# Rebalanced start-up loads of the first head over three DMA queues, a finer-grained tail (projection, final add, stores), a direct transpose of the last head, and a new spacing of the token mixing

A Trainium2 kernel in raw Bass, reviewed for correctness before it was run.

## The reference

~~~python
import numpy as np
import jax
import jax.numpy as jnp
def _softmax(x, axis=-1):
    return jax.nn.softmax(x, axis=axis)
def _gelu(x):
    return jax.nn.gelu(x, approximate=True)
def _silu(x):
    return jax.nn.silu(x)
def _sigmoid(x):
    return jax.nn.sigmoid(x)
def _layernorm(x, axis=-1, eps=1e-05):
    m = jnp.mean(x, axis=axis, keepdims=True)
    v = jnp.var(x, axis=axis, keepdims=True)
    return (x - m) / jnp.sqrt(v + eps)
def _scatter_add(tgt, idx, src, axis=0):
    return tgt.at[idx].add(src)
def _segment_sum(src, seg, n):
    return jax.ops.segment_sum(src, seg, n)
kernel_name = 'mk_prb_d1_jaxref_r8_197b30'
def setup_inputs(seed: int=0):
    np.random.seed(seed)
    _w = jnp.asarray
    def _L0_attn_setup():
        import jax, jax.numpy as jnp
        import numpy as np
        import math
        HIDDEN = 128
        HEADS = 16
        HEAD_DIM = HIDDEN // HEADS
        key = jax.random.key(seed)
        ks = jax.random.split(key, 7)
        B, S = (2, 256)
        scale = 1.0 / math.sqrt(HIDDEN)
        return {'x': jax.random.normal(ks[0], (B, S, HIDDEN), dtype=jnp.float32), 'Wq': jax.random.normal(ks[1], (HIDDEN, HIDDEN), dtype=jnp.float32) * scale, 'Wk': jax.random.normal(ks[2], (HIDDEN, HIDDEN), dtype=jnp.float32) * scale, 'Wv': jax.random.normal(ks[3], (HIDDEN, HIDDEN), dtype=jnp.float32) * scale, 'Wo': jax.random.normal(ks[4], (HIDDEN, HIDDEN), dtype=jnp.float32) * scale, 'quantum_phase': jax.random.normal(ks[5], (HEADS, HEAD_DIM), dtype=jnp.float32), 'quantum_amplitude': jnp.ones((HEADS, HEAD_DIM), dtype=jnp.float32)}
    _L0_attn_in = _L0_attn_setup()
    def _L0_ffn_setup():
        import jax, jax.numpy as jnp
        import numpy as np
        TOP_K = 2
        key = jax.random.key(seed)
        k1, k2, k3, k4 = jax.random.split(key, 4)
        B, S, H, F, E = (2, 256, 128, 352, 8)
        hidden_states = jax.random.normal(k1, (B, S, H), dtype=jnp.float32)
        wqkv = jax.random.normal(k2, (3 * E, H), dtype=jnp.float32) * 0.02
        w1 = jax.random.normal(k3, (E, 2 * F, H), dtype=jnp.float32) * 0.02
        w2 = jax.random.normal(k4, (E, H, F), dtype=jnp.float32) * 0.02
        return {'hidden_states': hidden_states, 'wqkv': wqkv, 'w1': w1, 'w2': w2}
    _L0_ffn_in = _L0_ffn_setup()
    _d = {'L0_attn_x': _L0_attn_in['x'], 'L0_attn_Wq': _L0_attn_in['Wq'], 'L0_attn_Wk': _L0_attn_in['Wk'], 'L0_attn_Wv': _L0_attn_in['Wv'], 'L0_attn_Wo': _L0_attn_in['Wo'], 'L0_attn_quantum_phase': _L0_attn_in['quantum_phase'], 'L0_attn_quantum_amplitude': _L0_attn_in['quantum_amplitude'], 'L0_ffn_wqkv': _L0_ffn_in['wqkv'], 'L0_ffn_w1': _L0_ffn_in['w1'], 'L0_ffn_w2': _L0_ffn_in['w2']}
    _x0 = _d['L0_attn_x']
    _d['L0_attn_x'] = jax.random.normal(jax.random.fold_in(jax.random.key(seed), 1), (1, 2048, 128), dtype=_x0.dtype)
    del _x0
    return _d
def reference(L0_attn_x, L0_attn_Wq, L0_attn_Wk, L0_attn_Wv, L0_attn_Wo, L0_attn_quantum_phase, L0_attn_quantum_amplitude, L0_ffn_wqkv, L0_ffn_w1, L0_ffn_w2):
    def _L0_attn_ref(x, Wq, Wk, Wv, Wo, quantum_phase, quantum_amplitude):
        import jax, jax.numpy as jnp
        import numpy as np
        import math
        HIDDEN = 128
        HEADS = 16
        HEAD_DIM = HIDDEN // HEADS
        B, S, d = x.shape
        H, D = (HEADS, HEAD_DIM)
        mod = (jnp.cos(quantum_phase) * quantum_amplitude)[None, :, None, :]
        def proj(W):
            return (x @ W).reshape(B, S, H, D).transpose(0, 2, 1, 3)
        q = proj(Wq) * mod
        k = proj(Wk) * mod
        v = proj(Wv) * mod
        scores = jnp.einsum('bhid,bhjd->bhij', q, k) / math.sqrt(D)
        idx = jnp.arange(S, dtype=jnp.float32)
        cos_mat = jnp.cos(2.0 * math.pi * (idx[:, None] - idx[None, :]) / S)
        scores = scores * cos_mat
        w = jax.nn.softmax(scores, axis=-1)
        w = (w + jnp.roll(w, 1, axis=-1)) / math.sqrt(2.0)
        out = jnp.einsum('bhij,bhjd->bhid', w, v)
        out = out.transpose(0, 2, 1, 3).reshape(B, S, d)
        return out @ Wo
    def _L0_ffn_ref(hidden_states, wqkv, w1, w2):
        import jax, jax.numpy as jnp
        import numpy as np
        TOP_K = 2
        b, s, h = hidden_states.shape
        E = w1.shape[0]
        mixed = hidden_states @ wqkv.T
        q, k, v = jnp.split(mixed, 3, axis=-1)
        q = q.astype(jnp.float32)
        k = k.astype(jnp.float32)
        v = v.astype(jnp.float32)
        attn = jax.nn.softmax(q[..., :, None] * k[..., None, :], axis=-1)
        logits = jnp.einsum('bsej,bsj->bse', attn, v).reshape(-1, E)
        top_logits, idx = jax.lax.top_k(logits, TOP_K)
        scores = jax.nn.softmax(top_logits.astype(jnp.float32), axis=-1).astype(hidden_states.dtype)
        N = b * s
        x = hidden_states.reshape(N, h)
        token_ids = jnp.repeat(jnp.arange(N), TOP_K)
        expert_ids = idx.reshape(-1)
        x_rep = x[token_ids]
        out = jnp.zeros_like(x_rep)
        for e in range(E):
            h1 = x_rep @ w1[e].T
            a, g = jnp.split(h1, 2, axis=-1)
            he = jax.nn.silu(a) * g @ w2[e].T
            out = out + jnp.where((expert_ids == e)[:, None], he, jnp.zeros((), out.dtype))
        out = out * scores.reshape(-1, 1)
        combined = out.reshape(N, TOP_K, h).sum(axis=1)
        return combined.reshape(b, s, h)
    x = L0_attn_x
    xn = _layernorm(x, axis=-1)
    x = x + _L0_attn_ref(xn, L0_attn_Wq, L0_attn_Wk, L0_attn_Wv, L0_attn_Wo, L0_attn_quantum_phase, L0_attn_quantum_amplitude) + _L0_ffn_ref(xn, L0_ffn_wqkv, L0_ffn_w1, L0_ffn_w2)
    return x
_drawn_inputs = setup_inputs
def setup_inputs(seed=0):
    import zlib
    import numpy as np
    out = dict(_drawn_inputs(seed))
    spreads = {'L0_attn_quantum_amplitude': (1.0, 0.6)}
    factors = {'L0_attn_Wq': 3.564,
     'L0_attn_Wk': 3.18,
     'L0_attn_quantum_phase': 3.175,
     'L0_ffn_wqkv': 8.0,
     'L0_ffn_w1': 8.0,
     'L0_ffn_w2': 8.0}
    for name, (base, spread) in spreads.items():
        noise = np.random.default_rng([zlib.crc32(name.encode()), seed]).standard_normal(out[name].shape)
        drawn = base * np.exp(spread * noise) if base else spread * noise
        out[name] = jnp.asarray(drawn.astype(out[name].dtype))
    for name, factor in factors.items():
        out[name] = (out[name] * factor).astype(out[name].dtype)
    return out
~~~

## The kernel before

This version passed the check below.

Parts that the change does not touch are left out, as marked.

~~~python
from contextlib import ExitStack
import numpy as np
import concourse.bass as bass
from concourse import mybir
F32 = mybir.dt.float32
BF16 = mybir.dt.bfloat16
F16 = mybir.dt.float16
ALU = mybir.AluOpType
ACT = mybir.ActivationFunctionType
AX = mybir.AxisListType.X
P = 128
S = 2048
DM = 128
H = 16
D = 8
E = 8
F = 352
NT = S // P
CW = 512
NC = S // CW
FCH = [(0, 128), (128, 128), (256, 96)]
NF = len(FCH)
TILES = (2 * S + E * (P - 1)) // P
GROUP = 4
GROUPS = -(-TILES // GROUP)
ROW_PAIRS = -(-TILES // 2)
FP = NF * P
WITH_PLACE = DM + 4
ROWS = 2 * D
KQ = 1 + 3 * ROWS
HALF = S // 2
GROUP_TILES = 2
GROUPS_A_ROUND = 3
RING = GROUP_TILES * GROUPS_A_ROUND
PROBS = 3 * RING
PER_HEAD = NT * NC
SCORE_TILES = H * PER_HEAD
QUADS = PER_HEAD // NC
HALVES = 2
HW = CW // HALVES
SCORE_GROUPS = SCORE_TILES // GROUP_TILES
ROUNDS = -(-SCORE_TILES // RING)
SIDE_BANK = 6
V_BANKS = (7, 5)
FIRST_BANKS = (4, SIDE_BANK)
O_BANK = 7
EXACT = 2
PLAIN = H - EXACT
JOBS = EXACT * NT * 2
PAIR_EXP_AT = 2
TOP_EXP_AT = 8
RANK_AT = 8
GATES_AT = 9
SECOND_AT = 21
ORDER_AT = 10
EXACT_LOADS_AT = 22
JOBS_AT = 25
EXPERTS_AT = 45
JOBS_BESIDE = 32
JOBS_BEFORE = JOBS - JOBS_BESIDE
TWO_JOBS = JOBS_BEFORE - (EXPERTS_AT - JOBS_AT)
ROWS_AT = EXPERTS_AT - 2
SCATTER_AT = 11
ROUNDS_A_TILE = 3
TURN_AT = EXPERTS_AT + ROUNDS_A_TILE * JOBS_BESIDE
LATE_AT = 11
LATE = 2 * (16 - 12)
ROTATIONS = 12 + LATE
LAST_TURNS = 10
PARTS_AT = (14, 19)
SQUARES_AT = (16, 20)
STAGE_AT = 26
MIXED_FIRST = (6, 4)
FIRST_LOADS = 14
FIRST_NORMALISED = 12
HALF_HEADS = H // 2
EARLY = HALF_HEADS - EXACT
EXACT_AT = TURN_AT + 1
ADD_AT = 12
ISQ8 = float(1.0 / np.sqrt(D))
TWO_PI = 2.0 * np.pi
PI_A = 6.28125
PI_B = float(np.float32(2.0 ** -20 * np.floor((TWO_PI - PI_A) * 2.0 ** 20)))
PI_C = float(TWO_PI - PI_A - PI_B)
ROUND = 12582912.0
PI_DOWN = 3.1415925
LOWEST = -3.0e38
EPS = 1e-5
PROJ_BANKS = (2, 3, 0, 1, 2, 3, 0, 1, 2, 3, 0, 1)
SUM_BANKS = (4, 6, 5, 0)
SPREAD = 4.3
ROOT_GUESS = float(0x5F3759DF)
ROOT_STEPS = 2
LEAST = float(np.exp(-62.0))
MOST = 1e33
ONES = 3
STAGES = 4
OPERAND = 64.0
SHIFT_STEP = 2048.0
TO_SHIFT = OPERAND * OPERAND / SHIFT_STEP
ABOVE = 30.0 / ISQ8 * TO_SHIFT
def build(nc, x, Wq, Wk, Wv, Wo, phase, amp, wqkv, w1, w2, ident_in, desc_in, cs_in, sel_in, tri_in, below_in, count_in, heads_in, earlier_in, of_head_in, places_in, out):
    scratch = nc.dram_tensor("qk_parts", [2, H, 2, ROWS, S], F16, kind="Internal").ap()
    shift_rows = nc.dram_tensor("shift_rows", [H, S], F16, kind="Internal").ap()
    kept_x = nc.dram_tensor("kept_x", [P, S], F32, kind="Internal").ap()
    whole = nc.dram_tensor("whole_qk", [2, H, ROWS, S], F32, kind="Internal").ap()
    slots_x = nc.dram_tensor("slots_x", [GROUPS * GROUP * P, WITH_PLACE], F32, kind="Internal").ap()
    results = nc.dram_tensor("results", [2 * S + TILES * P, DM], F32, kind="Internal").ap()
# ... lines 109 to 112 left out
    with ExitStack() as ctx:
        def sb(name, shape, dt):
            return ctx.enter_context(nc.sbuf_tensor(name, shape, dt))
        def sem(name):
            return ctx.enter_context(nc.semaphore(name))
# ... lines 118 to 224 left out
        ps = ctx.enter_context(nc.psum_tensor("ps", [P, 8, CW], F32))
# ... lines 226 to 248 left out
        xgT_ready, a_ready, g_ready, gate_ready, a_taken = (
            sem(n) for n in ("xgT_ready", "a_ready", "g_ready", "gate_ready", "a_taken"))
        hidT_ready, y_ready, y_copied, y_added = (
            sem(n) for n in ("hidT_ready", "y_ready", "y_copied", "y_added"))
        staged_ld = [sem(f"staged_ld{i}") for i in range(STAGES)]
        aug_ld = [sem(f"aug_ld{i}") for i in range(2)]
        first_ld = sem("first_ld")
        exact_ld, exact_shift_ld = sem("exact_ld"), sem("exact_shift_ld")
        score_ready, exp_done, pv_done, vh_ready = (sem(n) for n in ("score_ready", "exp_done", "pv_done", "vh_ready"))
        m_ready, m_reduced, mx_ready, mxT_ready, exact_shift_ready = (
            sem(n) for n in ("m_ready", "m_reduced", "mx_ready", "mxT_ready", "exact_shift_ready"))
        o_copied, o_turned, rden_ready, attn_ready = (sem(n) for n in ("o_copied", "o_turned", "rden_ready", "attn_ready"))
        whole_ld, whole_wr, whole_cs, whole_x_ld = (sem(n) for n in ("whole_ld", "whole_wr", "whole_cs", "whole_x_ld"))
        w_proj, w_rot, w_rows, w_max, w_taken, w_mx, w_mxT, w_shift, w_shift_ld = (
            sem(n) for n in ("w_proj", "w_rot", "w_rows", "w_max", "w_taken", "w_mx", "w_mxT", "w_shift", "w_shift_ld"))
        w_score, w_exp, w_pv, w_out, w_turned, w_rden, w_head = (
            sem(n) for n in ("w_score", "w_exp", "w_pv", "w_out", "w_turned", "w_rden", "w_head"))
        at_ps, at_ready, fin_ps, fin_ready, out_wr, wo_ready = (
            sem(n) for n in ("at_ps", "at_ready", "fin_ps", "fin_ready", "out_wr", "wo_ready"))
        block = ctx.enter_context(nc.Block())
        def after(eng, signal, value):
            if not (isinstance(value, int) and value <= 0):
                eng.wait_ge(signal, value)
        def first_of(g):
            return GROUP_TILES * g
# ... lines 274 to 323 left out
        def quads_in(pieces):
            return [u // HALVES for u in pieces if u % HALVES == HALVES - 1]
        def groups_of_round(r):
            return range(GROUPS_A_ROUND * r, min(GROUPS_A_ROUND * (r + 1), SCORE_GROUPS))
        def load_operands(eng, h, q, k, half, loaded):
            def one(ap):
                return ap.rearrange("o a r n -> (o a r) n")
            at = 64 * half
            cols = slice(HALF * half, HALF * half + HALF)
            eng.dma_start(q[at + 1:at + 1 + ROWS, :], one(scratch[0, bass.ds(h, 1), 0:1, :, :])).then_inc(loaded, 16)
            eng.dma_start(q[at + 1 + ROWS:at + KQ, :], one(scratch[0, bass.ds(h, 1), :, :, :])).then_inc(loaded, 16)
            eng.dma_start(k[at + 1:at + 1 + 2 * ROWS, :], one(scratch[1, bass.ds(h, 1), :, :, cols])).then_inc(loaded, 16)
            eng.dma_start(k[at + 1 + 2 * ROWS:at + KQ, :], one(scratch[1, bass.ds(h, 1), 0:1, :, cols])).then_inc(loaded, 16)
        def load_first(eng, part, which, halves):
            rows = parts[0:P:ROWS // 2, which, part, :]
            for half in halves:
                to = (qa[0], ka[:, 0, :])[which]
                cols = (slice(0, S), slice(HALF * half, HALF * half + HALF))[which]
                for block in (((0, 1), (2,)), ((0, 2), (1,)))[which][part]:
                    at = 64 * half + 1 + ROWS * block
                    eng.dma_start(to[at:at + ROWS, :], rows[:, cols]).then_inc(first_ld, 16)
        def load_first_shift(eng):
            eng.wait_ge(shift_ready, 1)
            for half in range(2):
                eng.dma_start(qa[0][64 * half:64 * half + 1, :].rearrange("o (t p) -> o t p", p=P),
                              shift[0:NT, 0, :]).then_inc(first_ld, 16)
        def run_again(eng):
            eng.wait_ge(again_ready, 1)
            return eng.If(eng.value_load(again[0:1, 0:1], min_val=0, max_val=H * S) != 0)
        @block.sync
        def _(sp):
            for i in range(4):
                sp.dma_start(acc[:, 4 * i:4 * i + 4, :], x_v[:, 4 * i:4 * i + 4, :]).then_inc(x_in[i], 16)
            sp.dma_start(ident[:], ident_in).then_inc(ident_ld, 16)
            sp.dma_start(desc[:], desc_in).then_inc(const_ld, 16)
# ... lines 359 to 368 left out
            for i in range(0, GROUPS * GROUP, 5):
                sp.dma_start(tiles_x[:, i:i + 5, :], vh[:].rearrange("p a t d -> p (a t d)")[:, 0:5 * WITH_PLACE]
                             .rearrange("p (n d) -> p n d", d=WITH_PLACE)).then_inc(zeros_wr, 16)
            def store_part(i, part):
                if part == 0:
                    sp.wait_ge(hi_ready, i + 1)
                else:
                    sp.wait_ge(parts_ready, i + 1)
                g, which = i // 2, i % 2
                sp.dma_start(scratch[which, 8 * g:8 * g + 8, part, :, :].rearrange("h r n -> r h n"),
                             parts[:, i, part, :]).then_inc(scratch_wr, 16)
            def load_shift(p, h, half):
                sp.dma_start(qa[p % 2][64 * half:64 * half + 1, :], shift_rows[bass.ds(h, 1), :]).then_inc(aug_ld[p % 2], 16)
            def load_head(p):
                sp.wait_ge(order_ready, 1 if p < EARLY else 2)
                sp.wait_ge(shift_wr, 16 if p < EARLY else 32)
                if p >= EARLY:
                    sp.wait_ge(scratch_wr, 8 * 16)
# ... lines 387 to 420 left out
                sp.dma_start(w1_of[k], w1[bass.ds(e, 1), :, :].rearrange("o p f -> (o p) f")).then_inc(staged_ld[k], 16)
                sp.dma_start(w2_of[k], w2[bass.ds(e, 1), :, :, :].rearrange("o p f h -> (o p) f h")).then_inc(staged_ld[k], 16)
            def store_shifts(g):
                sp.wait_ge(shift_ready, g + 1)
                sp.dma_start(shift_rows[HALF_HEADS * g:HALF_HEADS * g + HALF_HEADS, :].rearrange("h (t p) -> (h t) p", p=P),
                             shift[:, g, :]).then_inc(shift_wr, 16)
            store_part(0, 0)
            load_first(sp, 0, 0, range(2))
            store_part(1, 0)
            store_part(0, 1)
            load_first(sp, 1, 0, range(2))
            sp.wait_ge(rows_ready, 1)
            load_first(sp, 0, 1, range(2))
            store_part(1, 1)
            load_first_shift(sp)
            store_shifts(0)
            sp.wait_ge(scratch_wr, 4 * 16)
            load_head(1)
            sp.wait_ge(wrap_ready, 1)
            sp.wait_ge(xt_ready, NC)
            sp.dma_start(kept_x, xnT[:, 0:S]).then_inc(x_kept, 16)
            for r, _, _, _ in rounds():
# ... lines 443 to 453 left out
                if r == EXACT_LOADS_AT:
                    sp.wait_ge(scratch_wr, 8 * 16)
                    sp.wait_ge(rows_ready, 2)
                    sp.wait_ge(order_ready, 2)
                    for i in range(EXACT):
# ... lines 459 to 475 left out
            def attend_whole():
                sp.wait_ge(attn_ready, H)
                sp.dma_start(cs[:], cs_in).then_inc(whole_cs, 16)
                sp.wait_ge(fin_ready, 4)
                sp.dma_start(whole_x, kept_x).then_inc(whole_x_ld, 16)
                sp.wait_ge(w_rot, 16)
                for i in range(4):
                    g, which = i // 2, i % 2
                    for half in range(2):
                        sp.dma_start(whole[which, 8 * g:8 * g + 8, 8 * half:8 * half + 8, :].rearrange("h r n -> r h n"),
                                     whole_rotated[i][64 * half:64 * half + 64, :]).then_inc(whole_wr, 16)
                sp.wait_ge(whole_wr, 8 * 16)
                with sp.Fori(0, H) as h:
                    sp.wait_ge(w_head, h + 1)
                    for to, which in ((whole_q, 0), (whole_k, 1)):
                        sp.dma_start(to[1:1 + ROWS, :], whole[which, bass.ds(h, 1), :, :].rearrange("o r n -> (o r) n")).then_inc(whole_ld, 16)
                    sp.wait_ge(w_shift, h + 1)
                    sp.dma_start(whole_q[0:1, :].rearrange("o (t p) -> o t p", p=P), whole_shift[:]).then_inc(w_shift_ld, 16)
            with run_again(sp):
                attend_whole()
                sp.wait_ge(fin_ready, 8)
            for q in range(4):
                sp.wait_ge(fin_ready, q + 1)
                sp.dma_start(out_v[:, 4 * q:4 * q + 4, :], total[:, 4 * q:4 * q + 4, :]).then_inc(out_wr, 16)
            sp.wait_ge(out_wr, 4 * 16)
        @block.gpsimd
        def _(pool):
            nc.gpsimd.memset(vh[:], 0.0).then_inc(zeros_ready, 1)
            nc.gpsimd.memset(vaug[:], 1.0).then_inc(ones_ready, 1)
            nc.gpsimd.memset(ka[:], SHIFT_STEP).then_inc(rows_ready, 1)
            nc.gpsimd.memset(before_t[:], 0.0).then_inc(ones_ready, 1)
            nc.gpsimd.memset(ones[:], 1.0).then_inc(ones_ready, 1)
            pool.wait_ge(wmat_ld, 4 * 16)
            nc.gpsimd.tensor_tensor(squared_w[:], wmat[:, 0:2, :], wmat[:, 0:2, :], ALU.mult).then_inc(squared_ready, 1)
            for c in range(NC):
                if c < NC - 1:
                    pool.wait_ge(xt_ready, c + 2)
                else:
                    pool.wait_ge(wrap_ready, 1)
                nc.gpsimd.tensor_tensor(paired_x[:, CW * c:CW * c + CW], xnT[:, CW * c:CW * c + CW], xnT[:, CW * c + 1:CW * c + CW + 1],
                                        ALU.add).then_inc(paired_ready, 1)
            def first_values():
                nc.gpsimd.tensor_copy(vh[:, 0, :, 0:D + 1], vaug[:, 0, :, :]).then_inc(vh_ready, 1)
            def head_values(p):
                if p == EARLY:
                    pool.wait_ge(order_ready, 2)
                h = pool.value_load(head_order[0:1, p:p + 1], min_val=0, max_val=H - 1)
                nc.gpsimd.tensor_copy(vh[:, p % 2, :, 0:D + 1], vaug[:, bass.ds(h, 1), :, :].rearrange("p o t d -> p (o t) d")).then_inc(vh_ready, 1)
            def scatter_result(m):
                if m == 0:
                    pool.wait_ge(rows_of_ready, 1)
                pool.wait_ge(y_copied, m + 1)
                nc.gpsimd.indirect_dma_start(results, bass.IndirectOffsetOnAxis(ap=row_of[:, m:m + 1], axis=0),
                                             y[:, m % 4, :], None).then_inc(y_wr[m % 4], 16)
            pool.wait_ge(v_ready, 4)
            pool.wait_ge(ones_ready, ONES)
            pool.wait_ge(zeros_wr, GROUPS * GROUP // 5 * 16)
            first_values()
            pool.wait_ge(order_ready, 1)
            head_values(1)
            nc.gpsimd.memset(qe_store[:], 0.0).then_inc(rows_ready, 1)
            pool.wait_ge(xn_ready, NT)
            pool.wait_ge(slot_ready, 1)
            pool.wait_ge(placed, 4)
            def scatter_rows(j):
                r, t = j // NT, j % NT
# ... lines 542 to 544 left out
            for w in range(SCATTER_AT, H * QUADS):
                i = w - SCATTER_AT
                if i < 2 * NT:
                    pool.wait_ge(pv_done, w * HALVES)
                    scatter_rows(i)
                if w % QUADS == 0 and w // QUADS + 1 < H:
                    pool.wait_ge(pv_done, w * HALVES)
                    head_values(w // QUADS + 1)
                if w in result_at:
                    scatter_result(result_at[w])
        @block.scalar
        def _(act):
            for src, at in ((phase, 0), (amp, 1)):
                act.dma_start(ang[:, at, :], src).then_inc(phase_ld, 16)
            act.wait_ge(var_ready, 1)
            nc.scalar.activation(ve[:, 1, :], ve[:, 0, :], ACT.Sqrt).then_inc(sd_ready, 1)
            act.wait_ge(wqkv_ps, 1)
            nc.scalar.copy(wqkvT[:], ps[:, 2, 0:3 * E]).then_inc(wqkv_ready, 1)
            act.wait_ge(ang_ready, 1)
            nc.scalar.activation(ang[:, 5, :], ang[:, 4, :], ACT.Sin, scale=0.5).then_inc(sin_ready, 1)
            for c in range(NC):
                act.wait_ge(xt_ps, c + 1)
                nc.scalar.copy(xnT[:, CW * c:CW * c + CW], ps[:, c % 2, :]).then_inc(xt_ready, 1)
            act.wait_ge(xt_ready, 1)
            nc.scalar.copy(xnT[:, S:S + 1], xnT[:, 0:1]).then_inc(wrap_ready, 1)
            act.wait_ge(ident_ld, 16)
            nc.scalar.activation(warm[:], ident[:, 0:1], ACT.Sqrt)
            def values(q):
                act.wait_ge(v_ps, q + 1)
                nc.scalar.copy(vaug[:, :, 4 * q:4 * q + 4, 0:D],
                               ps[:, V_BANKS[q % 2], :].rearrange("p (t h d) -> p h t d", t=4, h=H)).then_inc(v_ready, 1)
            def high_part(i):
                act.wait_ge(rot_ready, 4 * (i + 1))
                nc.scalar.copy(parts[:, i, 0, :], rotated[i]).then_inc(hi_ready, 1)
            def square(i):
                act.wait_ge(hi_ready, i + 1)
                nc.scalar.activation(squares[i], parts[:, i, 0, :], ACT.Square, scale=1.0 / OPERAND,
                                     accum_out=square_sum[:, i:i + 1]).then_inc(norm_parts, 1)
            def other_of_first():
                act.wait_ge(square_ready, 1)
                nc.scalar.activation(other[:, 0:HALF_HEADS, :].rearrange("p h t -> p t h"), mean_square[:, :, 0:HALF_HEADS], ACT.Sqrt,
                                     scale=SPREAD * SPREAD).then_inc(other_ready, 1)
            high_part(0)
            square(0)
            high_part(1)
            square(1)
            act.wait_ge(ones_ready, ONES)
            values(0)
            act.wait_ge(parts_ready, 2)
            act.wait_ge(rows_ready, 1)
            load_first(act, 1, 1, range(2))
            values(1)
            other_of_first()
            values(2)
            nc.scalar.activation(warm[:], ident[:, 0:1], ACT.Exp)
            values(3)
            def gate_of(m):
                act.wait_ge(a_ready, m + 1)
                after(act, hidT_ready, m - 1)
                nc.scalar.activation(turned_gate[:, m % 2, :], ps[:, SIDE_BANK, 0:FP], ACT.Tanh, scale=0.5).then_inc(gate_ready, 1)
            def weights(g):
                tiles = group_tiles(g)
                act.wait_ge(score_ready, g + 1)
                if tiles[-1] >= PROBS:
                    act.wait_ge(pv_done, quads_for(tiles[-1] - PROBS + 1) * HALVES)
                nc.scalar.activation(probs[:, prob_of(tiles[0]):prob_of(tiles[-1]) + 1, :],
                                     ps[:, bank_of(tiles[0]):bank_of(tiles[-1]) + 1, :],
                                     ACT.Exp, scale=ISQ8 / (OPERAND * OPERAND)).then_inc(exp_done, 1)
            def project(r):
                for q in range(4):
                    act.wait_ge(at_ps, 4 * r + q + 1)
                    nc.scalar.copy(attnT[:, 0:S].rearrange("p (c b j) -> p b c j", c=NC, j=32)[:, 4 * q:4 * q + 4, :, :],
                                   ps[:, q, :].rearrange("p (b c j) -> p b c j", b=4, c=NC)).then_inc(at_ready, 1)
            for r in range(ROUNDS):
                m, step = expert_step(r)
# ... lines 620 to 623 left out
                if r == PAIR_EXP_AT:
                    act.wait_ge(gexp_in, 1)
                    nc.scalar.activation(pair[:], pair[:], ACT.Exp).then_inc(gexp_out, 1)
                if r == TOP_EXP_AT:
                    act.wait_ge(gexp_in, 2)
                    nc.scalar.activation(top[:, 5, :], top[:, 4, :], ACT.Exp).then_inc(gexp_out, 1)
            project(0)
            with run_again(act):
                with act.Fori(0, H) as h:
                    for t in range(NT):
                        act.wait_ge(w_score, h * NT + (t + 1))
                        nc.scalar.activation(probs[:, 0:NC, :], ps[:, 0:NC, :], ACT.Exp, scale=ISQ8).then_inc(w_exp, 1)
                project(1)
        @block.vector
        def _(dve):
            chain = [0]
            def then(ins):
                chain[0] += 1
                ins.then_inc(dve_step, 1)
                dve.wait_ge(dve_step, chain[0])
            for t in range(NT):
                if t % 4 == 0:
                    dve.wait_ge(x_in[t // 4], 16)
                ins = nc.vector.bn_stats(stats[:, t, :], acc[:, t, :])
            then(ins)
            for t in range(NT):
# ... lines 650 to 676 left out
            def rest(i):
                if i >= 2:
                    nc.vector.tensor_copy(parts[:, i, 0, :], rotated[i]).then_inc(hi_ready, 1)
                dve.wait_ge(hi_ready, i + 1)
                nc.vector.tensor_tensor(parts[:, i, 1, :], rotated[i], parts[:, i, 0, :], ALU.subtract).then_inc(parts_ready, 1)
            def rotate(n):
                i, c = n // NC, n % NC
# ... lines 684 to 692 left out
            def square_late(i):
                dve.wait_ge(parts_ready, i + 1)
                then(nc.vector.scalar_tensor_tensor(squares[i], parts[:, i, 0, :], 1.0 / (OPERAND * OPERAND), parts[:, i, 0, :], ALU.mult, ALU.mult,
                                                    accum_out=square_sum[:, i:i + 1]))
# ... lines 697 to 719 left out
            def shifts(g):
                dve.wait_ge(other_ps, g + 1)
                nc.vector.tensor_scalar(shift[:, g, :], ps[:, FIRST_BANKS[g], P:2 * P], -TO_SHIFT, None, ALU.mult).then_inc(shift_ready, 1)
            def reach_of_heads():
                dve.wait_ge(norms_ps, 1)
# ... lines 725 to 876 left out
            def add_results():
                dve.wait_ge(results_ld, 4 * 16)
                for r in range(2):
                    for q in range(4):
                        if r == 1:
                            dve.wait_ge(y_added, q + 1)
                        here = acc[:, 4 * q:4 * q + 4, :]
                        nc.vector.tensor_tensor(here, here, gathered[:, 4 * q:4 * q + 4, r, :], ALU.add).then_inc(y_added, 1)
            def copy_out(p):
                dve.wait_ge(pv_done, QUADS * (p + 1) * HALVES)
                after(dve, o_turned, p)
                nc.vector.tensor_copy(osb[:], ps[:, O_BANK, :]).then_inc(o_copied, 1)
            def normalise(p):
                dve.wait_ge(order_ready, 1 if p < EARLY else 2)
                h = dve.value_load(head_order[0:1, p:p + 1], min_val=0, max_val=H - 1)
                dve.wait_ge(o_copied, p + 1)
                after(dve, attn_ready, p)
                after(dve, sums_kept, p)
                nc.vector.transpose(osbT[:], osb[:]).then_inc(o_turned, 1)
                dve.wait_ge(o_turned, p + 1)
                nc.vector.tensor_copy(weight_sums[:, p, :], turned[:, :, D]).then_inc(sums_kept, 1)
                nc.vector.reciprocal(rden[:], turned[:, :, D:D + 1]).then_inc(rden_ready, 1)
                dve.wait_ge(rden_ready, p + 1)
                nc.vector.tensor_tensor(attn[:, :, bass.ds(h * D, D)], turned[:, :, 0:D], rden[:].to_broadcast([P, NT, D]), ALU.mult).then_inc(attn_ready, 1)
            def take_max(j):
                h, i, c = job_at(j)
                dve.wait_ge(m_ready, j + 1)
                nc.vector.tensor_reduce(m4[:, NT * h + i, c:c + 1], ps[:, SIDE_BANK, :], AX, ALU.max).then_inc(m_reduced, 1)
# ... lines 905 to 910 left out
            for r, jobs, ahead, behind in rounds():
# ... lines 912 to 922 left out
                    dve.wait_ge(square_ready, 2)
                    other_of_second()
                if r == SECOND_AT + 3:
                    shifts(1)
                for w in quads_in(range(ahead.start, behind.stop)):
                    p, k = w // QUADS, w % QUADS
                    if k == QUADS - 1:
                        copy_out(p)
                    if p == 1 and k == FIRST_NORMALISED:
                        dve.wait_ge(x_kept, 16)
                    if p >= 1 and k == (FIRST_NORMALISED if p == 1 else 2):
                        normalise(p - 1)
                    if p == H - 1 and k == ADD_AT:
                        add_results()
                if step == 0:
# ... lines 938 to 963 left out
            all_sums = weight_sums[:].rearrange("p h t -> p (h t)")
            then(nc.vector.tensor_scalar(in_range[:, 0, :], all_sums, LEAST, None, ALU.is_ge))
            then(nc.vector.scalar_tensor_tensor(in_range[:, 1, :], all_sums, MOST, in_range[:, 0, :], ALU.is_le, ALU.mult))
            nc.vector.tensor_reduce(fine[:], in_range[:, 1, :], AX, ALU.add).then_inc(fine_ready, 1)
            def add_attention(r, q):
                dve.wait_ge(fin_ps, 4 * r + q + 1)
                nc.vector.tensor_tensor(total[:, 4 * q:4 * q + 4, :], acc[:, 4 * q:4 * q + 4, :],
                                        ps[:, SUM_BANKS[q], :].rearrange("p (t d) -> p t d", t=4), ALU.add).then_inc(fin_ready, 1)
            dve.wait_ge(y_added, 8)
            dve.wait_ge(fine_ps, 1)
            then(nc.vector.tensor_scalar(missing[:], ps[0:1, 7, 0:1], -1.0, float(H * S), ALU.mult, ALU.add))
            nc.vector.tensor_copy(again[:], missing[:]).then_inc(again_ready, 1)
            for q in range(4):
                add_attention(0, q)
            def attend_whole():
# ... lines 979 to 985 left out
                nc.vector.memset(whole_k[0:1, :], 1.0).then_inc(w_rows, 1)
                nc.vector.memset(rden[:], 0.0).then_inc(w_head, 1)
                with dve.Fori(0, H) as h:
                    dve.wait_ge(w_head, h + 1)
# ... lines 990 to 996 left out
                    dve.wait_ge(w_pv, h * NT + NT)
                    nc.vector.tensor_copy(osb[:], ps[:, 4, :]).then_inc(w_out, 1)
                    dve.wait_ge(w_out, h + 1)
                    nc.vector.transpose(osbT[:], osb[:]).then_inc(w_turned, 1)
                    dve.wait_ge(w_turned, h + 1)
                    nc.vector.reciprocal(rden[:], turned[:, :, D:D + 1]).then_inc(w_rden, 1)
                    dve.wait_ge(w_rden, h + 1)
                    nc.vector.tensor_tensor(attn[:, :, bass.ds(h * D, D)], turned[:, :, 0:D], rden[:].to_broadcast([P, NT, D]), ALU.mult).then_inc(w_head, 1)
            with run_again(dve):
                attend_whole()
# ... lines 1007 to 1009 left out
        def _(pe):
# ... lines 1011 to 1096 left out
                rotate(n)
            for t in range(8):
                values(t)
            rotate(8)
            rotate(9)
            rotate(10)
            for t in range(MIXED_FIRST[0]):
                mix_tokens(t)
            square_sums(0)
            for t in range(8, 12):
                values(t)
            turn_other(0)
            rotate(11)
            for t in range(12, NT):
                values(t)
            for t in range(MIXED_FIRST[0], sum(MIXED_FIRST)):
                mix_tokens(t)
            def widen(m, b, ready):
                if m == 0:
                    pe.wait_ge(order_ready, 2)
                    pe.wait_ge(slot_ready, 1)
                    pe.wait_ge(m_reduced, jobs_beside(0))
# ... lines 1119 to 1141 left out
            def expert_work(r):
# ... lines 1143 to 1146 left out
                elif step == 1 and m < TILES:
                    widen(m, 0, a_ready)
                elif step == 2 and m < TILES:
                    widen(m, 1, g_ready)
            def project(r, q):
                if r == 0:
                    pe.wait_ge(attn_ready, H)
                else:
                    pe.wait_ge(w_head, H + 1)
                for k in range(4):
                    ins = nc.tensor.transpose(ps[:, q, P * k:P * k + P], attn[:, 4 * q + k, :], ident[:])
                ins.then_inc(at_ps, 1)
            def project_out(r, q):
                for k in range(4):
                    t = 4 * q + k
                    ins = nc.tensor.matmul(ps[:, SUM_BANKS[q], DM * k:DM * k + DM], attnT[:, P * t:P * t + P], wo_mod[:], start=True, stop=True)
                ins.then_inc(fin_ps, 1)
            def keep_on(n):
                for _ in range(n):
                    nc.tensor.matmul(ps[:, SIDE_BANK, 0:P], ones[:], ones[:], start=True, stop=True)
            def project_all(r):
                if r == 0:
                    pe.wait_ge(y_copied, TILES)
                    keep_on(LAST_TURNS)
                for q in range(4):
                    project(r, q)
                if r == 0:
                    pe.wait_ge(fine_ready, 1)
                    nc.tensor.matmul(ps[0:1, 7, 0:1], ones[:, 0:1], fine[:], start=True, stop=True).then_inc(fine_ps, 1)
                pe.wait_ge(at_ready, 4 * r + 4)
                for q in range(4):
                    project_out(r, q)
            def operands(p):
                if p < PLAIN:
                    return qa[p % 2][:], ka[:, p % 2, :]
                return qe[:, p - PLAIN, :], ka[:, 2 + p - PLAIN, :]
            def scores(g):
                after(pe, exp_done, g - GROUPS_A_ROUND + 1)
                for n in group_tiles(g):
                    p, o, c, b = tile_at(n)
                    if n == 0:
                        pe.wait_ge(first_ld, FIRST_LOADS * 16)
                    elif n % PER_HEAD == 0 and p < PLAIN:
                        pe.wait_ge(aug_ld[p % 2], (p + 1) // 2 * 10 * 16)
                    elif n % PER_HEAD == 0:
                        pe.wait_ge(exact_shift_ld, EXACT * 2 * 16)
                    q, k = operands(p)
                    at = 64 * b
                    ins = nc.tensor.matmul(ps[:, bank_of(n), :], k[at:at + KQ, P * o:P * o + P], q[at:at + KQ, CW * c:CW * c + CW],
                                           start=True, stop=True, tile_position=(at, 0))
                ins.then_inc(score_ready, 1)
            def weighted_values(u):
                w, half = u // HALVES, u % HALVES
                p, k = w // QUADS, w % QUADS
                tiles = tiles_of_quad(w)
# ... lines 1202 to 1210 left out
                for n in tiles:
                    _, o, c, b = tile_at(n)
                    ins = nc.tensor.matmul(ps[32 * c:32 * c + 32, O_BANK, cols], vh[:, p % 2, o + 8 * b, :],
                                           probs[:, prob_of(n), cols], start=k == 0, stop=u == QUADS * HALVES * (p + 1) - 1, tile_position=(0, 32 * c))
                ins.then_inc(pv_done, HALVES if k == 0 else 1)
            def max_job(j, m):
                h, i, c = job_at(j)
# ... lines 1218 to 1225 left out
                nc.tensor.matmul(ps[:, SIDE_BANK, :], qe[at:at + KQ, h, P * i:P * i + P],
                                 near_keys(ka[at:at + KQ, 2 + h, :], i), start=True, stop=True,
                                 tile_position=(at, 0)).then_inc(m_ready, 1)
            def turn_maxima():
                pe.wait_ge(mx_ready, 1)
# ... lines 1231 to 1235 left out
            for r, jobs, ahead, behind in rounds():
                for g in groups_of_round(r):
                    scores(g)
                for j in jobs[0]:
                    max_job(j, expert_step(r)[0])
                if r == TURN_AT:
                    turn_maxima()
                if r == 0:
                    for t in range(sum(MIXED_FIRST), NT):
                        mix_tokens(t)
                if r == RANK_AT:
                    rank_tokens()
                if LATE_AT <= r < LATE_AT + LATE:
                    rotate_late(r - LATE_AT)
                if r == SECOND_AT + 1:
# ... lines 1251 to 1294 left out
            with run_again(pe):
                pe.wait_ge(fin_ready, 4)
                attend_whole()
                project_all(1)
_INS = ["L0_attn_x", "L0_attn_Wq", "L0_attn_Wk", "L0_attn_Wv", "L0_attn_Wo", "L0_attn_quantum_phase",
        "L0_attn_quantum_amplitude", "L0_ffn_wqkv", "L0_ffn_w1", "L0_ffn_w2"]
def kernel(**inputs):
# ... lines 1302 to 1305 left out
    shape_constants = {
        "identity": np.eye(P, dtype=np.float32),
        "descending": np.tile(np.arange(E, 0, -1, dtype=np.float32), (P, 1)),
        "cos_sin": np.repeat(rows, P // 2, axis=0),
        "head_of_row": np.tile(np.eye(8, dtype=np.float32), (2 * D, 1)),
        "earlier": np.triu(np.ones((P, P), np.float32), 1),
        "lower_expert": np.tile(np.tril(np.ones((E, E), np.float32), -1), (P, 1, 1)),
# ... lines 1313 to 1315 left out
        "head_of_column": np.kron(np.eye(2, dtype=np.float32), np.tile(np.eye(8, dtype=np.float32), (D, 1))),
# ... lines 1317 to 1329 left out
    for name in ("in_L0_attn_quantum_phase", "in_L0_attn_quantum_amplitude"):
        by_half = [np.tile(arrays[name][8 * g:8 * g + 8, :].T.reshape(P // 2), 2) for g in range(2)]
        arrays[name] = np.ascontiguousarray(np.stack(by_half + [arrays[name].reshape(P)], axis=1))
    arrays.update(shape_constants)
    for name, a in arrays.items():
        args.append(nc.dram_tensor(name, a.shape, mybir.dt.from_np(a.dtype), kind="ExternalInput").ap())
    out = nc.dram_tensor("out", (1, S, DM), F32, kind="ExternalOutput").ap()
# ... lines 1337 to 1340 left out
~~~

## The change

The change shortens the head and tail of the kernel. The first head's operand rows are loaded straight from `parts` by the sync and GpSimd queues as soon as each part exists, ahead of the stores to `scratch`, and the GpSimd loads count on their own semaphore. At the end, the last head is transposed directly out of PSUM, each output projection starts once its own quarter of `attnT` is copied, and two engines store the output quarters. The token mixing on TensorE is spread over more places so that the first scores can start earlier.

~~~diff
--- before.py
+++ after.py
@@ -69,10 +69,10 @@
 LAST_TURNS = 10
 PARTS_AT = (14, 19)
 SQUARES_AT = (16, 20)
 STAGE_AT = 26
-MIXED_FIRST = (6, 4)
-FIRST_LOADS = 14
+MIXED = (3, 8, 13)
+FIRST_LOADS, FIRST_SOFT_LOADS = 9, 5
 FIRST_NORMALISED = 12
 HALF_HEADS = H // 2
 EARLY = HALF_HEADS - EXACT
 EXACT_AT = TURN_AT + 1
@@ -251,9 +251,9 @@
         hidT_ready, y_ready, y_copied, y_added = (
             sem(n) for n in ("hidT_ready", "y_ready", "y_copied", "y_added"))
         staged_ld = [sem(f"staged_ld{i}") for i in range(STAGES)]
         aug_ld = [sem(f"aug_ld{i}") for i in range(2)]
-        first_ld = sem("first_ld")
+        first_ld, first_soft_ld = sem("first_ld"), sem("first_soft_ld")
         exact_ld, exact_shift_ld = sem("exact_ld"), sem("exact_shift_ld")
         score_ready, exp_done, pv_done, vh_ready = (sem(n) for n in ("score_ready", "exp_done", "pv_done", "vh_ready"))
         m_ready, m_reduced, mx_ready, mxT_ready, exact_shift_ready = (
             sem(n) for n in ("m_ready", "m_reduced", "mx_ready", "mxT_ready", "exact_shift_ready"))
@@ -333,21 +333,22 @@
             eng.dma_start(q[at + 1:at + 1 + ROWS, :], one(scratch[0, bass.ds(h, 1), 0:1, :, :])).then_inc(loaded, 16)
             eng.dma_start(q[at + 1 + ROWS:at + KQ, :], one(scratch[0, bass.ds(h, 1), :, :, :])).then_inc(loaded, 16)
             eng.dma_start(k[at + 1:at + 1 + 2 * ROWS, :], one(scratch[1, bass.ds(h, 1), :, :, cols])).then_inc(loaded, 16)
             eng.dma_start(k[at + 1 + 2 * ROWS:at + KQ, :], one(scratch[1, bass.ds(h, 1), 0:1, :, cols])).then_inc(loaded, 16)
-        def load_first(eng, part, which, halves):
+        def store_quarter(eng, q):
+            eng.wait_ge(fin_ready, q + 1)
+            eng.dma_start(out_v[:, q:NT:4, :], total[:, q:NT:4, :]).then_inc(out_wr, 16)
+        def load_first(eng, part, which, half, loaded=first_ld):
             rows = parts[0:P:ROWS // 2, which, part, :]
-            for half in halves:
-                to = (qa[0], ka[:, 0, :])[which]
-                cols = (slice(0, S), slice(HALF * half, HALF * half + HALF))[which]
-                for block in (((0, 1), (2,)), ((0, 2), (1,)))[which][part]:
-                    at = 64 * half + 1 + ROWS * block
-                    eng.dma_start(to[at:at + ROWS, :], rows[:, cols]).then_inc(first_ld, 16)
-        def load_first_shift(eng):
+            to = (qa[0], ka[:, 0, :])[which]
+            cols = (slice(0, S), slice(HALF * half, HALF * half + HALF))[which]
+            for block in (((0, 1), (2,)), ((0, 2), (1,)))[which][part]:
+                at = 64 * half + 1 + ROWS * block
+                eng.dma_start(to[at:at + ROWS, :], rows[:, cols]).then_inc(loaded, 16)
+        def load_first_shift(eng, half):
             eng.wait_ge(shift_ready, 1)
-            for half in range(2):
-                eng.dma_start(qa[0][64 * half:64 * half + 1, :].rearrange("o (t p) -> o t p", p=P),
-                              shift[0:NT, 0, :]).then_inc(first_ld, 16)
+            eng.dma_start(qa[0][64 * half:64 * half + 1, :].rearrange("o (t p) -> o t p", p=P),
+                          shift[0:NT, 0, :]).then_inc(first_ld, 16)
         def run_again(eng):
             eng.wait_ge(again_ready, 1)
             return eng.If(eng.value_load(again[0:1, 0:1], min_val=0, max_val=H * S) != 0)
         @block.sync
@@ -423,17 +424,20 @@
             def store_shifts(g):
                 sp.wait_ge(shift_ready, g + 1)
                 sp.dma_start(shift_rows[HALF_HEADS * g:HALF_HEADS * g + HALF_HEADS, :].rearrange("h (t p) -> (h t) p", p=P),
                              shift[:, g, :]).then_inc(shift_wr, 16)
-            store_part(0, 0)
-            load_first(sp, 0, 0, range(2))
-            store_part(1, 0)
-            store_part(0, 1)
-            load_first(sp, 1, 0, range(2))
+            sp.wait_ge(hi_ready, 1)
+            load_first(sp, 0, 0, 0)
             sp.wait_ge(rows_ready, 1)
-            load_first(sp, 0, 1, range(2))
-            store_part(1, 1)
-            load_first_shift(sp)
+            sp.wait_ge(hi_ready, 2)
+            load_first(sp, 0, 1, 0)
+            sp.wait_ge(parts_ready, 1)
+            for half in range(2):
+                load_first(sp, 1, 0, half)
+            load_first_shift(sp, 0)
+            for part in range(2):
+                for i in range(2):
+                    store_part(i, part)
             store_shifts(0)
             sp.wait_ge(scratch_wr, 4 * 16)
             load_head(1)
             sp.wait_ge(wrap_ready, 1)
@@ -493,11 +497,10 @@
                     sp.dma_start(whole_q[0:1, :].rearrange("o (t p) -> o t p", p=P), whole_shift[:]).then_inc(w_shift_ld, 16)
             with run_again(sp):
                 attend_whole()
                 sp.wait_ge(fin_ready, 8)
-            for q in range(4):
-                sp.wait_ge(fin_ready, q + 1)
-                sp.dma_start(out_v[:, 4 * q:4 * q + 4, :], total[:, 4 * q:4 * q + 4, :]).then_inc(out_wr, 16)
+            for q in (0, 2):
+                store_quarter(sp, q)
             sp.wait_ge(out_wr, 4 * 16)
         @block.gpsimd
         def _(pool):
             nc.gpsimd.memset(vh[:], 0.0).then_inc(zeros_ready, 1)
@@ -513,8 +516,15 @@
                 else:
                     pool.wait_ge(wrap_ready, 1)
                 nc.gpsimd.tensor_tensor(paired_x[:, CW * c:CW * c + CW], xnT[:, CW * c:CW * c + CW], xnT[:, CW * c + 1:CW * c + CW + 1],
                                         ALU.add).then_inc(paired_ready, 1)
+            pool.wait_ge(hi_ready, 1)
+            load_first(pool, 0, 0, 1, first_soft_ld)
+            pool.wait_ge(hi_ready, 2)
+            load_first(pool, 0, 1, 1, first_soft_ld)
+            pool.wait_ge(parts_ready, 2)
+            for half in range(2):
+                load_first(pool, 1, 1, half, first_soft_ld)
             def first_values():
                 nc.gpsimd.tensor_copy(vh[:, 0, :, 0:D + 1], vaug[:, 0, :, :]).then_inc(vh_ready, 1)
             def head_values(p):
                 if p == EARLY:
@@ -589,14 +599,12 @@
             high_part(1)
             square(1)
             act.wait_ge(ones_ready, ONES)
             values(0)
-            act.wait_ge(parts_ready, 2)
-            act.wait_ge(rows_ready, 1)
-            load_first(act, 1, 1, range(2))
             values(1)
             other_of_first()
             values(2)
+            load_first_shift(act, 1)
             nc.scalar.activation(warm[:], ident[:, 0:1], ACT.Exp)
             values(3)
             def gate_of(m):
                 act.wait_ge(a_ready, m + 1)
@@ -633,8 +641,12 @@
                     for t in range(NT):
                         act.wait_ge(w_score, h * NT + (t + 1))
                         nc.scalar.activation(probs[:, 0:NC, :], ps[:, 0:NC, :], ACT.Exp, scale=ISQ8).then_inc(w_exp, 1)
                 project(1)
+                act.wait_ge(fin_ready, 8)
+            for q in (1, 3):
+                store_quarter(act, q)
+            act.wait_ge(out_wr, 4 * 16)
         @block.vector
         def _(dve):
             chain = [0]
             def then(ins):
@@ -888,15 +900,18 @@
                 nc.vector.tensor_copy(osb[:], ps[:, O_BANK, :]).then_inc(o_copied, 1)
             def normalise(p):
                 dve.wait_ge(order_ready, 1 if p < EARLY else 2)
                 h = dve.value_load(head_order[0:1, p:p + 1], min_val=0, max_val=H - 1)
-                dve.wait_ge(o_copied, p + 1)
+                if p < H - 1:
+                    dve.wait_ge(o_copied, p + 1)
+                else:
+                    dve.wait_ge(pv_done, QUADS * H * HALVES)
                 after(dve, attn_ready, p)
                 after(dve, sums_kept, p)
-                nc.vector.transpose(osbT[:], osb[:]).then_inc(o_turned, 1)
+                nc.vector.transpose(osbT[:], osb[:] if p < H - 1 else ps[:, O_BANK, :]).then_inc(o_turned, 1)
                 dve.wait_ge(o_turned, p + 1)
+                nc.vector.reciprocal(rden[:], turned[:, :, D:D + 1]).then_inc(rden_ready, 1)
                 nc.vector.tensor_copy(weight_sums[:, p, :], turned[:, :, D]).then_inc(sums_kept, 1)
-                nc.vector.reciprocal(rden[:], turned[:, :, D:D + 1]).then_inc(rden_ready, 1)
                 dve.wait_ge(rden_ready, p + 1)
                 nc.vector.tensor_tensor(attn[:, :, bass.ds(h * D, D)], turned[:, :, 0:D], rden[:].to_broadcast([P, NT, D]), ALU.mult).then_inc(attn_ready, 1)
             def take_max(j):
                 h, i, c = job_at(j)
@@ -925,9 +940,9 @@
                 if r == SECOND_AT + 3:
                     shifts(1)
                 for w in quads_in(range(ahead.start, behind.stop)):
                     p, k = w // QUADS, w % QUADS
-                    if k == QUADS - 1:
+                    if k == QUADS - 1 and p < H - 1:
                         copy_out(p)
                     if p == 1 and k == FIRST_NORMALISED:
                         dve.wait_ge(x_kept, 16)
                     if p >= 1 and k == (FIRST_NORMALISED if p == 1 else 2):
@@ -966,9 +981,9 @@
             then(nc.vector.scalar_tensor_tensor(in_range[:, 1, :], all_sums, MOST, in_range[:, 0, :], ALU.is_le, ALU.mult))
             nc.vector.tensor_reduce(fine[:], in_range[:, 1, :], AX, ALU.add).then_inc(fine_ready, 1)
             def add_attention(r, q):
                 dve.wait_ge(fin_ps, 4 * r + q + 1)
-                nc.vector.tensor_tensor(total[:, 4 * q:4 * q + 4, :], acc[:, 4 * q:4 * q + 4, :],
+                nc.vector.tensor_tensor(total[:, q:NT:4, :], acc[:, q:NT:4, :],
                                         ps[:, SUM_BANKS[q], :].rearrange("p (t d) -> p t d", t=4), ALU.add).then_inc(fin_ready, 1)
             dve.wait_ge(y_added, 8)
             dve.wait_ge(fine_ps, 1)
             then(nc.vector.tensor_scalar(missing[:], ps[0:1, 7, 0:1], -1.0, float(H * S), ALU.mult, ALU.add))
@@ -1099,18 +1114,18 @@
                 values(t)
             rotate(8)
             rotate(9)
             rotate(10)
-            for t in range(MIXED_FIRST[0]):
+            for t in range(MIXED[0]):
                 mix_tokens(t)
             square_sums(0)
             for t in range(8, 12):
                 values(t)
             turn_other(0)
             rotate(11)
             for t in range(12, NT):
                 values(t)
-            for t in range(MIXED_FIRST[0], sum(MIXED_FIRST)):
+            for t in range(MIXED[0], MIXED[1]):
                 mix_tokens(t)
             def widen(m, b, ready):
                 if m == 0:
                     pe.wait_ge(order_ready, 2)
@@ -1156,10 +1171,11 @@
                 for k in range(4):
                     ins = nc.tensor.transpose(ps[:, q, P * k:P * k + P], attn[:, 4 * q + k, :], ident[:])
                 ins.then_inc(at_ps, 1)
             def project_out(r, q):
+                pe.wait_ge(at_ready, 4 * r + q + 1)
                 for k in range(4):
-                    t = 4 * q + k
+                    t = 4 * k + q
                     ins = nc.tensor.matmul(ps[:, SUM_BANKS[q], DM * k:DM * k + DM], attnT[:, P * t:P * t + P], wo_mod[:], start=True, stop=True)
                 ins.then_inc(fin_ps, 1)
             def keep_on(n):
                 for _ in range(n):
@@ -1171,10 +1187,10 @@
                 for q in range(4):
                     project(r, q)
                 if r == 0:
                     pe.wait_ge(fine_ready, 1)
+                    pe.wait_ge(o_turned, H)
                     nc.tensor.matmul(ps[0:1, 7, 0:1], ones[:, 0:1], fine[:], start=True, stop=True).then_inc(fine_ps, 1)
-                pe.wait_ge(at_ready, 4 * r + 4)
                 for q in range(4):
                     project_out(r, q)
             def operands(p):
                 if p < PLAIN:
@@ -1184,8 +1200,9 @@
                 after(pe, exp_done, g - GROUPS_A_ROUND + 1)
                 for n in group_tiles(g):
                     p, o, c, b = tile_at(n)
                     if n == 0:
+                        pe.wait_ge(first_soft_ld, FIRST_SOFT_LOADS * 16)
                         pe.wait_ge(first_ld, FIRST_LOADS * 16)
                     elif n % PER_HEAD == 0 and p < PLAIN:
                         pe.wait_ge(aug_ld[p % 2], (p + 1) // 2 * 10 * 16)
                     elif n % PER_HEAD == 0:
@@ -1239,10 +1256,10 @@
                 for j in jobs[0]:
                     max_job(j, expert_step(r)[0])
                 if r == TURN_AT:
                     turn_maxima()
-                if r == 0:
-                    for t in range(sum(MIXED_FIRST), NT):
+                if r < 2:
+                    for t in range(*((MIXED[1], MIXED[2]), (MIXED[2], NT))[r]):
                         mix_tokens(t)
                 if r == RANK_AT:
                     rank_tokens()
                 if LATE_AT <= r < LATE_AT + LATE:
~~~

## The check

The check is the build for the chip, then a run in the instruction-level simulator with its race detector on. The run must end, and the outputs must be finite and agree with the reference within bounds. The ways it can end:

A. it passes
B. a data race: two accesses to the same memory (SBUF, PSUM or DRAM) that nothing orders, a PSUM bank conflict among them
C. a semaphore race: a wait that different increments can meet, or an increment or clear that is not ordered with a wait and can change what the wait sees
D. deadlock or hang: instructions wait on each other for ever, whether the build finds the cycle, the simulator stops, or the run times out
E. NaN or inf turns up in an output or on the way
F. wrong values: finite, but they differ from the reference by more than the check allows
G. a read of memory that was never written or still holds another tile's data, or an access out of bounds
H. the build refuses the kernel: no space, an operand or instruction that the hardware rules do not allow, or a check of the builder such as low-precision accumulation
I. the chip stops the program with an error

## The review, before the run

**First head's loads (least trust).** TensorE now waits on two semaphores before tile 0: `pe.wait_ge(first_soft_ld, FIRST_SOFT_LOADS * 16)` and `pe.wait_ge(first_ld, FIRST_LOADS * 16)`, with `FIRST_LOADS, FIRST_SOFT_LOADS = 9, 5`. The arguments of `load_first` are `(eng, part, which, half, loaded)`. The table `(((0, 1), (2,)), ((0, 2), (1,)))[which][part]` gives two DMAs for part 0 and one for part 1, for queries and keys alike.

Increments on `first_ld`:
- `load_first(sp, 0, 0, 0)`: 2.
- `load_first(sp, 0, 1, 0)`: 2.
- `load_first(sp, 1, 0, half)` over two halves: 2.
- `load_first_shift(sp, 0)`: 1.
- `load_first_shift(act, 1)`: 1.

The sum is 8 DMAs, or 128.

Increments on `first_soft_ld`:
- `load_first(pool, 0, 0, 1)`: 2.
- `load_first(pool, 0, 1, 1)`: 2.
- `load_first(pool, 1, 1, half, first_soft_ld)` over two halves: 2.

The sum is 6 DMAs, or 96.

The total of 14 is right, but the split is 8/6 and the constants say 9/5. The old calls summed to exactly 4+2+4+2+2 = 14, the old wait, so the omitted unchanged lines should hold no further increment of `first_ld`.

TensorE therefore waits for 144 on a semaphore that stops at 128. No score is issued, `score_ready` stays 0, ScalarE blocks in `weights(0)`, and the other engines stall behind it.

**The other half of the miscount.** The wait for 80 of 96 can be met by any five of six DMAs. The Trainium skill's DMA page says that DMAs on one queue do not complete in order, so this is also a semaphore race. If the detector judges the wait as it passes, this could be reported before the stall. No data race follows from it, because the matmul that would read a late row never issues.

**`ka` memset against GpSimd's own load.** The sync engine keeps `sp.wait_ge(rows_ready, 1)`, but GpSimd loads `ka` with no such wait. It comes after `memset(ka[:], SHIFT_STEP)` in program order, with later GpSimd work and cross-engine waits in between. This is a lesser suspicion.

**Sources of the loads.** `hi_ready` 1 and 2, then `parts_ready` 1 or 2, precede the matching reads of `parts`. The four `store_part` calls still come before `sp.wait_ge(scratch_wr, 4 * 16)`. Safe.

**Shift row.** ScalarE's shift load follows `values(2)`. VectorE's `shifts(0)` needs `turn_other(0)`, which TensorE issues after tokens 8–11. There is no cycle.

**Projection.** Copy `q` fills 32-column blocks `4q..4q+3` in each of four 512-column chunks, which is tiles `t = 4k + q`. `project_out` now uses those tiles and waits `at_ready >= 4r+q+1`. `total[:, q:NT:4, :]` and `out_v[:, q:NT:4, :]` match. Bank 0 is rewritten only for q = 3, after all four copies. Safe.

**Output stores.** Two DMAs come from each of two engines, and both engines wait for the full 64 on `out_wr`. ScalarE also waits `fin_ready >= 8` in the rerun branch. Safe.

**Last head.** The direct transpose waits for the final `pv_done` and reads bank 7. `pe.wait_ge(o_turned, H)` protects that bank from the one-column matmul. Moving the reciprocal before the sums copy keeps the guards on `rden` and `osbT`. The dtypes of `osb` and `osbT` are not shown, which leaves a small build risk.

**Mixing.** Ranges 0–3, 3–8, 8–13 and 13–16 cover all 16 tokens once. Its PSUM bank is not visible.

**Numerics.** The arithmetic is unchanged apart from the route of the last transpose.

Chances: A 3%, B 6%, C 19%, D 66%, E 1%, F 1%, G 1%, H 2%, I 1%.

Forecast: D

## The result

The version failed with a semaphore race.

~~~text
SemaphoreRace: PE (I-5774) waits for semaphore $188 first_soft_ld >= 80, which can be met by Pool (I-1647) (incremented it to 16), Pool (I-1648) (incremented it to 32), Pool (I-1650) (incremented it to 48), Pool (I-1651) (incremented it to 64), Pool (I-1653) (incremented it to 80) and also by Pool (I-1648) (incremented it to 32), Pool (I-1650) (incremented it to 48), Pool (I-1651) (incremented it to 64), Pool (I-1653) (incremented it to 80), Pool (I-1654) (incremented it to 96): on hardware the wait may pass after either.
~~~

## The repair

A later version passed the same check. Against the failing version:

~~~diff
--- before.py
+++ after.py
@@ -65,19 +65,19 @@
 TURN_AT = EXPERTS_AT + ROUNDS_A_TILE * JOBS_BESIDE
 LATE_AT = 11
 LATE = 2 * (16 - 12)
 ROTATIONS = 12 + LATE
 LAST_TURNS = 10
 PARTS_AT = (14, 19)
 SQUARES_AT = (16, 20)
 STAGE_AT = 26
 MIXED = (3, 8, 13)
-FIRST_LOADS, FIRST_SOFT_LOADS = 9, 5
+FIRST_LOADS, FIRST_SOFT_LOADS = 8, 6
 FIRST_NORMALISED = 12
 HALF_HEADS = H // 2
 EARLY = HALF_HEADS - EXACT
 EXACT_AT = TURN_AT + 1
 ADD_AT = 12
 ISQ8 = float(1.0 / np.sqrt(D))
 TWO_PI = 2.0 * np.pi
 PI_A = 6.28125
 PI_B = float(np.float32(2.0 ** -20 * np.floor((TWO_PI - PI_A) * 2.0 ** 20)))
~~~

## Why

The fault is the line `FIRST_LOADS, FIRST_SOFT_LOADS = 9, 5`. The change splits the first head's loads over two semaphores, but the two constants do not match the number of DMAs that signal each one.

`load_first` issues two DMAs for part 0 and one for part 1. The table `(((0, 1), (2,)), ((0, 2), (1,)))[which][part]` says so for queries and keys alike. GpSimd passes `first_soft_ld` in these calls:

- `load_first(pool, 0, 0, 1, first_soft_ld)`: 2 DMAs.
- `load_first(pool, 0, 1, 1, first_soft_ld)`: 2 DMAs.
- `load_first(pool, 1, 1, half, first_soft_ld)` over two halves: 2 DMAs.

That makes 6 DMAs of 16 each, so the semaphore ends at 96. TensorE waits in `scores` with `pe.wait_ge(first_soft_ld, FIRST_SOFT_LOADS * 16)`, which is 80. Five of the six DMAs meet that value, whichever five they are.

The tool's message says the same. It lists six Pool instructions, the last bringing the count to 96. One set that meets `>= 80` is the first five, I-1647 to I-1653. The other is the last five, I-1648 to I-1654. The wait therefore does not show that every GpSimd load has landed.

The other constant is wrong the opposite way. The sync engine puts 2 + 2 + 2 loads and one shift row on `first_ld`, and ScalarE adds one shift row through `load_first_shift(act, 1)`. That is 8 DMAs, or 128, while `pe.wait_ge(first_ld, FIRST_LOADS * 16)` asks for 144. By this count TensorE would block there for ever.

In `scores` the wait on `first_soft_ld` stands directly before the wait on `first_ld`, so TensorE comes to the ambiguous wait first. The tool reported the race, and no run shows the stall.

The repair changes only this line, to `FIRST_LOADS, FIRST_SOFT_LOADS = 8, 6`. The waits become 128 and 96, the full sums of their semaphores. Each can now be met only when all of its DMAs have completed, so the repair cures the fault instead of silencing the check. The 6 removes the reported race. By the count above the 8 removes the stall behind it, and a version with only one of the two values corrected was not run.

Everything else in the change is the same in the version that passed. The direct transpose of the last head, the strided tail, the two-engine stores, the new mixing ranges and the order of the GpSimd loads into `ka` after its own memset have nothing to do with the failure.

The evidence does not settle at what moment the detector judged the wait. It also does not show what the run would have reported next with the race detector off (not run).

## On a chip

Yes, by the code's count: TensorE would pass the first wait, perhaps early, and then wait for 144 on a semaphore that stops at 128, so the kernel would hang (not run). With only the soft count wrong, the first scores could read operand rows that had not landed. That rests on the Trainium skill's DMA page, which says that DMAs are not ordered among themselves and that only the full count means the data is there.

## The review in hindsight

The review named the cause and chose another letter. It counted 8 and 6 against the constants 9 and 5, and it wrote that the wait for 80 of 96 "can be met by any five of six DMAs". It then gave D 66% and C 19%.

The step that went wrong is the order of the two failures. The review went from "TensorE therefore waits for 144 on a semaphore that stops at 128" straight to the stall. It called the wait a semaphore race, but left its being reported first as a conditional: "If the detector judges the wait as it passes, this could be reported before the stall."

The code order pointed the other way. In `scores`, `pe.wait_ge(first_soft_ld, FIRST_SOFT_LOADS * 16)` stands before `pe.wait_ge(first_ld, FIRST_LOADS * 16)`, and the review quoted them in that order. TensorE must pass the ambiguous wait before it can block at the unreachable one. Since the check runs with the race detector on, the fault met first on that engine deserved the higher chance.

Its finding that the tail's tile order is safe agrees with the repaired version passing unchanged there. Its lesser suspicion about the `ka` memset was not borne out by the check, which passed with that code unchanged.

## What to carry to other kernels

When one completion semaphore is split into two, count the increments on each one separately, and do not be content that the total still agrees. A wait below the full sum of DMAs in flight can be met by different subsets of them, and a wait above the sum of all the increments its semaphore will get is never met. When a version has both faults, place the two waits in code order on their engine: here the tool reported the one that engine reaches first.
